# A change to a kernel

A Trainium2 kernel in raw Bass for eight cores. Each change is traced through the code before it is run; then its result is given, and at the end why.

## The inputs

From the reference program:

~~~python
kernel_name = 'mk_prb_d2_jaxref_1024_3c4736'
~~~

The reference program's inputs, by name, type and shape, before any split over the cores:

~~~text
L0_attn_x: float32 [8, 2048, 1024]
L0_attn_gamma: float32 [1024]
L0_attn_w_q: float32 [1024, 128]
L0_attn_w_kv: float32 [1024, 256]
L0_attn_w_out: float32 [128, 1024]
L0_ffn_Wr: float32 [1024, 8]
L0_ffn_br: float32 [8]
L0_ffn_W1: float32 [8, 1024, 4096]
L0_ffn_b1: float32 [8, 4096]
L0_ffn_W2: float32 [8, 4096, 1024]
L0_ffn_b2: float32 [8, 1024]
L1_attn_W_Q: float32 [32, 1024, 32]
L1_attn_W_K: float32 [32, 1024, 32]
L1_attn_W_V: float32 [2048, 1024, 1]
L1_attn_W_O: float32 [2048, 1, 1024]
L1_attn_b_Q: float32 [32, 32]
L1_attn_b_K: float32 [32, 32]
L1_attn_b_V: float32 [2048, 1]
L1_attn_virtual_k: float32 [16, 32, 32]
L1_attn_virtual_v: float32 [16, 2048, 1]
L1_ffn_W1: float32 [4096, 1024]
L1_ffn_b1: float32 [4096]
L1_ffn_W2: float32 [1024, 4096]
L1_ffn_b2: float32 [1024]
~~~

## The kernel

This version passes the check below. Parts that the changes do not touch are left out, as marked.

~~~python
import numpy as np
import ml_dtypes
from contextlib import ExitStack
import concourse.bass as bass
import concourse.mybir as mybir
from concourse.bass_utils import run_bass_kernel_spmd
F32 = mybir.dt.float32
BF16 = mybir.dt.bfloat16
I32 = mybir.dt.int32
U8 = mybir.dt.uint8
AX = mybir.AxisListType.X
OP = mybir.AluOpType
ACT = mybir.ActivationFunctionType
D = 1024
DT = 8
VKV = 16
# ... lines 17 to 20 left out
L1QSC = 32.0 ** -0.5
bfdt = ml_dtypes.bfloat16
SLOTS = 128
# ... lines 24 to 64 left out
CSHAPES = dict(ident32=(128, 128, F32), ident16=(128, 128, BF16),
# ... lines 66 to 72 left out
T = 2048
NT = T // 128
NCH = T // 512
def build():
# ... lines 77 to 89 left out
    wqf1 = dt("L1_WQ", [D, D], F32, kind="ExternalInput").ap()
    wkf1 = dt("L1_WK", [D, D], F32, kind="ExternalInput").ap()
# ... lines 92 to 96 left out
    vk1 = dt("L1_vk", [D, VKV], F32, kind="ExternalInput").ap()
    vv1_in = dt("L1_vv", [VKV, 2048], F32, kind="ExternalInput").ap()
# ... lines 99 to 105 left out
    sin_in = dt("c_sin", [128, T], F32, kind="ExternalInput").ap()
    cos_in = dt("c_cos", [128, T], F32, kind="ExternalInput").ap()
# ... lines 108 to 112 left out
    q_sc = dt("q_sc", [8, 128, T], BF16, kind="Internal").ap()
    k_sc = dt("k_sc", [8, 128, T + VKV], BF16, kind="Internal").ap()
    v_sc = dt("v_sc", [8, 128, NT + 1, 260], BF16, kind="Internal").ap()
# ... lines 116 to 121 left out
    def sbl(st, name, shape, ty, **kw):
        count[0] += 1
        return st.enter_context(nc.sbuf_tensor(f"{name}_{count[0]}", list(shape), ty, **kw))
    live_sems = []
    def sem(name):
        live_sems.append(nc.alloc_semaphore(name=name))
        return live_sems[-1]
# ... lines 129 to 133 left out
    xnT = sbl(st_xn, "xnT", (128, DT, T), BF16, side="right")
    acc = sbl(st_acc, "acc", (128, NT, D), F32, side="right")
    consts = {nm: sbl(es, "s_" + nm, (p_, f_), ty) for nm, (p_, f_, ty) in CSHAPES.items()}
# ... lines 137 to 142 left out
    bq_c = sbl(es, "bq_c", (128, 8), F32)
    bk_c = sbl(es, "bk_c", (128, 8), F32)
# ... lines 145 to 152 left out
    PS = [pA[:, 0:512], pA[:, 512:1024], pB[:, 0:512], pB[:, 512:1024],
          pC[:, 0:512], pC[:, 512:1024], pD[:, 0:512], pD[:, 512:1024]]
    PSB = [p.bitcast(BF16) for p in PS]
    ident32, ident16 = consts["ident32"], consts["ident16"]
    ones_row_bf, ones_row_f32 = consts["ones_row_bf"], consts["ones_row_f32"]
# ... lines 158 to 160 left out
        p_tr, v_ev, v_dr = sem("su_tr"), sem("su_ev"), sem("su_dr")
# ... lines 162 to 175 left out
                def _(sp):
                    for nm in CSHAPES:
                        sp.dma_start(out=consts[nm][:], in_=ci[nm]).then_inc(d_const, 16)
                    sp.wait_ge(v_z, 1)
                    nr = NTILE * SLOTS // 128
                    sp.dma_start(out=xs.rearrange("(p r) d -> p r d", p=128),
                                 in_=zrow[:].rearrange("p (o d) -> p o d", o=1).broadcast_to([128, nr, D])
                                 ).then_inc(d_z, 16)
                    sp.wait_ge(d_const, 16 * len(CSHAPES))
                    sp.wait_ge(d_z, 16)
                @block.gpsimd
                def _(pool):
                    pool.dma_start(out=graw[:], in_=g0).then_inc(d_par, 16)
                    pool.dma_start(out=wqf[:, :, 0:128],
                                   in_=wq0.rearrange("(a p) m -> p a m", p=128)).then_inc(d_par, 16)
                    pool.dma_start(out=wqf[:, :, 128:384],
                                   in_=wkv0.rearrange("(a p) m -> p a m", p=128)).then_inc(d_par, 16)
                    pool.dma_start(out=wrT[:], in_=wr0T.rearrange("e (a p) -> e a p", p=128)
                                   ).then_inc(d_par, 16)
                    pool.dma_start(out=bqrow[:, 0, :], in_=bq1).then_inc(d_par, 16)
                    pool.dma_start(out=bqrow[:, 1, :], in_=bk1).then_inc(d_par, 16)
                    pool.dma_start(out=b1frow[:], in_=b1_1).then_inc(d_par, 16)
                    pool.dma_start(out=br_b[:], in_=br0).then_inc(d_br, 16)
                    pool.wait_ge(d_br, 16)
                @block.tensor
                def _(pe):
                    pe.wait_ge(d_const, 16 * len(CSHAPES))
                    pe.wait_ge(d_par, 16 * 7)
                    for k, (src, dst, p_) in enumerate(todo):
                        if k >= 2:
                            pe.wait_ge(v_ev, k - 1)
                        pe.matmul(PS[k % 2][:, 0:p_], lhsT=src, rhs=ident32[0:p_, 0:p_],
                                  start=True, stop=True).then_inc(p_tr, 1)
                @block.vector
                def _(dve):
                    dve.memset(zrow[:], 0.0).then_inc(v_z, 1)
                    for k, (src, dst, p_) in enumerate(todo):
                        dve.wait_ge(p_tr, k + 1)
                        dve.tensor_copy(dst, PS[k % 2][:, 0:p_]).then_inc(v_ev, 1)
                    dve.wait_ge(d_par, 16 * 7)
                    dve.wait_ge(v_ev, len(todo))
                    for a in range(DT):
                        dve.tensor_scalar(out=wq_b[:, a, :], in0=wqf[:, a, 0:128],
                                          scalar1=gamma_c[:, a:a + 1], scalar2=QSC,
                                          op0=OP.mult, op1=OP.mult)
                        dve.tensor_scalar(out=wkv_b[:, a, :], in0=wqf[:, a, 128:384],
                                          scalar1=gamma_c[:, a:a + 1], scalar2=None, op0=OP.mult)
                    dve.tensor_copy(wr_b[:], wrtmp[:]).then_inc(v_dr, 1)
# ... lines 224 to 246 left out
                def _(sp):
                    for g in range(4):
                        sp.dma_start(out=acc[:, 4 * g:4 * g + 4, :], in_=srcv[:, 4 * g:4 * g + 4, :]
                                     ).then_inc(d_x[g], 16)
                    for i in range(NT):
                        if first:
                            sp.wait_ge(a_xn, i + 1)
                            sp.dma_start(out=xn_rows[i * 128:(i + 1) * 128, :], in_=xnb[:, i % 4, :]
                                         ).then_inc(d_st[i % 4], 16)
                        else:
                            sp.wait_ge(v_acc, i + 1)
                            sp.dma_start(out=o_out[i * 128:(i + 1) * 128, :], in_=acc[:, i, :]
                                         ).then_inc(d_st[i % 4], 16)
                    for j in range(4):
                        sp.wait_ge(d_st[j], 16 * NT // 4)
                if not first:
                    @block.gpsimd
                    def _(pool):
                        for i in range(NT):
                            if i >= 4:
                                pool.wait_ge(v_acc, i - 3)
                            pool.indirect_dma_start(
                                out=yg[:, i % 4, :], out_offset=None, in_=ys[:, :],
                                in_offset=bass.IndirectOffsetOnAxis(ap=slot_i[:, i:i + 1], axis=0)
                                ).then_inc(d_y[i % 4], 16)
# ... lines 272 to 365 left out
    def phase_l0_qkv(qT, kT, vT, S_full):
        p_q, v_q = sem("q_p"), sem("q_v")
        with nc.Block() as block:
            @block.tensor
            def _(pe):
                for c in range(NCH):
                    for wi in range(3):
                        g = c * 3 + wi
                        if g >= 4:
                            pe.wait_ge(v_q, g - 3)
                        for a in range(DT):
                            lhsT = wq_b[:, a, :] if wi == 0 else wkv_b[:, a, (wi - 1) * 128:wi * 128]
                            ins = pe.matmul(PS[g % 4], lhsT=lhsT, rhs=xnT[:, a, c * 512:(c + 1) * 512],
                                            start=(a == 0), stop=(a == DT - 1))
                        ins.then_inc(p_q, 1)
            @block.vector
            def _(dve):
                for c in range(NCH):
                    for wi in range(3):
                        g = c * 3 + wi
                        dve.wait_ge(p_q, g + 1)
                        dve.tensor_tensor(out=(qT, kT, vT)[wi][:, c * 512:(c + 1) * 512], in0=PS[g % 4],
                                          in1=S_full[:, c * 512:(c + 1) * 512],
                                          op=OP.mult).then_inc(v_q, 1)
    def phase_l0_state(qT, kT, vT, q_aug, q_tok, kvA, kvB, kvC):
        v_one, d_qa = sem("st_one"), sem("st_qa")
# ... lines 392 to 394 left out
        with ExitStack() as st:
# ... lines 396 to 401 left out
            with nc.Block() as block:
                @block.sync
                def _(sp):
                    for h in range(8):
                        sp.dma_start(out=q_aug[1:17, h, :], in_=qT[h * 16:(h + 1) * 16, :]
                                     ).then_inc(d_qa, 16)
                    sp.wait_ge(d_qa, 16 * 8)
                @block.vector
                def _(dve):
                    dve.memset(q_aug[0:1, :, :], 1.0)
                    dve.memset(k_tok[:, :, :, 0:1], 1.0)
                    dve.memset(v_tok[:, :, :, 0:1], 1.0).then_inc(v_one, 1)
# ... lines 414 to 423 left out
                    for i in range(NT):
# ... lines 425 to 430 left out
                        for j in range(16):
                            ins = dve.tensor_tensor(
                                out=kf2[:, i % 2, :, j * 16:(j + 1) * 16], in0=ksc[:],
                                in1=ksc[:, :, j:j + 1].broadcast_to([128, 8, 16]), op=OP.mult)
                        ins.then_inc(v_kf, 1)
                    for h in range(8):
                        for pi, (lo, hi, dst) in enumerate(parts):
                            g = h * 3 + pi
                            dve.wait_ge(p_kt, g + 1)
                            dve.tensor_copy(dst[:, h, :], PS[g % 2][0:(hi - lo), 0:17]).then_inc(v_kt, 1)
                @block.tensor
                def _(pe):
# ... lines 443 to 449 left out
                    pe.wait_ge(v_one, 1)
                    pe.wait_ge(v_tk, 3 * NT)
                    for i in range(NT):
                        pe.wait_ge(v_kf, i + 1)
                        for h in range(8):
                            pe.matmul(kvps[h][:, 0:17], lhsT=v_tok[:, i, h, :], rhs=k_tok[:, i, h, :],
                                      start=(i == 0), stop=False)
                            ins = pe.matmul(kvps[h][:, 17:273], lhsT=v_tok[:, i, h, :],
                                            rhs=kf2[:, i % 2, h, :], start=False, stop=(i == NT - 1))
                        ins.then_inc(p_kv, 1)
# ... lines 460 to 468 left out
                def _(act):
                    act.wait_ge(p_kv, NT)
                    for h in range(8):
                        act.copy(kvS[:, h, :], kvps[h]).then_inc(a_kv, 1)
    def phase_l0_out(q_aug, q_tok, kvA, kvB, kvC):
        d_wo, v_wz, v_qf, p_qt, v_qt = (sem("o_dwo"), sem("o_wz"), sem("o_vqf"), sem("o_pqt"), sem("o_vqt"))
        p_o, a_o, d_den = sem("o_po"), sem("o_ao"), [sem("o_dd0"), sem("o_dd1")]
        v_rc, p_b, v_sc, p_w, v_w = sem("o_rc"), sem("o_pb"), sem("o_sc"), sem("o_pw"), sem("o_vw")
        sel8 = consts["sel8"]
        with ExitStack() as st:
# ... lines 479 to 486 left out
            with nc.Block() as block:
                @block.gpsimd
                def _(pool):
                    pool.dma_start(out=wout2[1:17, :, :], in_=wo0.rearrange("(h e) m -> e h m", e=16),
                                   allow_slow_non_contiguous=True).then_inc(d_wo, 16)
                @block.sync
                def _(sp):
                    for g in range(8 * NCH):
                        sp.wait_ge(a_o, g + 1)
                        if g >= 8 and g % 8 == 0:
                            sp.wait_ge(v_rc, g // 8)
                        sp.dma_start(out=denL[g % 8:g % 8 + 1, :], in_=recS[0:1, g % 2, :]
                                     ).then_inc(d_den[g % 2], 16)
                @block.vector
                def _(dve):
                    dve.memset(wout2[0:1, :, :], 0.0).then_inc(v_wz, 1)
                    for c in range(NCH):
                        for jj in range(5):
                            if jj < 4:
# ... lines 506 to 513 left out
                                for j in range(16):
                                    ins = dve.tensor_tensor(
                                        out=qf2[:, jj % 2, :, j * 16:(j + 1) * 16], in0=qsc[:],
                                        in1=qsc[:, :, j:j + 1].broadcast_to([128, 8, 16]), op=OP.mult)
                                ins.then_inc(v_qf, 1)
# ... lines 519 to 535 left out
                        for h in range(8):
# ... lines 537 to 539 left out
                            dve.tensor_tensor(out=outS[:, h, :], in0=outS[:, h, :],
                                              in1=PS[4 + h % 2][0:17, :], op=OP.mult).then_inc(v_sc, 1)
                        for t in range(4):
                            for dch in range(2):
# ... lines 544 to 546 left out
                                dve.tensor_tensor(out=aslc, in0=aslc, in1=PS[6 + g % 2],
                                                  op=OP.add).then_inc(v_w, 1)
                @block.tensor
                def _(pe):
                    for c in range(NCH):
# ... lines 552 to 573 left out
                        for h in range(8):
                            g = 8 * c + h
                            if g >= 2:
                                pe.wait_ge(v_sc, g - 1)
                            pe.matmul(PS[4 + h % 2][0:17, :], lhsT=sel8[:, h * 17:(h + 1) * 17],
                                      rhs=recLb[:], start=True, stop=True).then_inc(p_b, 1)
                        pe.wait_ge(v_sc, 8 * (c + 1))
                        pe.wait_ge(d_wo, 16)
                        pe.wait_ge(v_wz, 1)
                        for t in range(4):
                            for dch in range(2):
# ... lines 585 to 587 left out
                                for h in range(8):
                                    ins = pe.matmul(PS[6 + g % 2], lhsT=outS[:, h, t * 128:(t + 1) * 128],
                                                    rhs=wout2[:, h, dch * 512:(dch + 1) * 512],
                                                    start=(h == 0), stop=(h == 7))
                                ins.then_inc(p_w, 1)
                @block.scalar
                def _(act):
                    for c in range(NCH):
                        for h in range(8):
                            g = 8 * c + h
                            act.wait_ge(p_o, g + 1)
                            if h == 0 and c >= 1:
                                act.wait_ge(p_w, 8 * c)
                            if g >= 2:
                                act.wait_ge(d_den[g % 2], 16 * (g // 2))
                            act.copy(outS[:, h, :], PS[2 + h % 2][0:17, :])
                            act.copy(recS[0:1, h % 2, :], PS[2 + h % 2][0:1, :]).then_inc(a_o, 1)
    def phase_route():
        d_rc, d_xr, d_sp = sem("r_dc"), sem("r_dxr"), sem("r_dsp")
        d_sc = [sem(f"r_dsc{j}") for j in range(4)]
        p_lg, v_df, a_ex, v_oh, p_rk, v_sl, v_tb = (sem("r_plg"), sem("r_vdf"), sem("r_aex"), sem("r_voh"),
                                                    sem("r_prk"), sem("r_vsl"), sem("r_vtb"))
        with ExitStack() as st:
# ... lines 611 to 635 left out
            with nc.Block() as block:
                @block.sync
                def _(sp):
                    for nm in RSHAPES:
                        sp.dma_start(out=rc[nm][:], in_=ci[nm]).then_inc(d_rc, 16)
                    sp.dma_start(out=xn_tok[:], in_=xn_rows.rearrange("(i p) d -> p i d", p=128)
                                 ).then_inc(d_xr, 16)
                    sp.dma_start(out=o_out.rearrange("(i p) d -> p i d", p=128), in_=acc[:]).then_inc(d_sp, 16)
                    sp.wait_ge(d_sp, 16)
                @block.tensor
                def _(pe):
                    for i in range(NT):
# ... lines 648 to 651 left out
                        ins = pe.matmul(psl, lhsT=ones_row_bf[:], rhs=br_b[:], start=False, stop=True)
                    ins.then_inc(p_lg, 1)
# ... lines 654 to 662 left out
                    for i in range(NT):
                        ins = pe.matmul(PS[2][:, 0:8], lhsT=rc["ones_sq_bf"][:], rhs=ohb[:, i, :],
                                        start=(i == 0), stop=(i == NT - 1))
                    ins.then_inc(p_rk, 1)
                @block.scalar
                def _(act):
                    act.wait_ge(v_df, 1)
                    act.activation(ex[:], df[:], ACT.Exp).then_inc(a_ex, 1)
                @block.vector
                def _(dve):
# ... lines 673 to 742 left out
                    dve.tensor_scalar(out=etab_i[0:1, 2, :], in0=et[0:1, 1:NTILE + 1], scalar1=16384.0, scalar2=None,
                                      op0=OP.mult).then_inc(v_tb, 1)
                @block.gpsimd
                def _(pool):
                    pool.wait_ge(d_xr, 16)
                    pool.wait_ge(v_sl, 1)
                    for i in range(NT):
                        if i >= 4:
                            pool.wait_ge(d_sc[i % 4], 16 * (i // 4))
                        pool.indirect_dma_start(
                            out=xs[:, :], out_offset=bass.IndirectOffsetOnAxis(ap=slot_i[:, i:i + 1], axis=0),
                            in_=xn_tok[:, i, :], in_offset=None).then_inc(d_sc[i % 4], 16)
                    for j in range(4):
                        pool.wait_ge(d_sc[j], 16 * NT // 4)
    def phase_moe():
# ... lines 758 to 764 left out
        with ExitStack() as st:
# ... lines 766 to 789 left out
            with nc.Block() as block:
# ... lines 791 to 856 left out
                def _(pe):
                    def turn(t):
# ... lines 859 to 863 left out
                        for a in range(DT):
                            ins = pe.transpose(PSB[3][:, a * 128:(a + 1) * 128],
                                               xr[:, t % 2, a * 128:(a + 1) * 128], ident16[:])
                        ins.then_inc(p_x, 1)
                    turn(0)
                    for u in range(8 * NTILE + 1):
                        if u < 8 * NTILE:
# ... lines 871 to 876 left out
                            for f in range(4):
                                for a in range(DT):
                                    ins = pe.matmul(PS[u % 3][:, f * SLOTS:(f + 1) * SLOTS],
                                                    lhsT=W1b[:, c, a, f * 128:(f + 1) * 128],
                                                    rhs=xsT[:, t % 2, a, :], start=(a == 0), stop=(a == DT - 1))
                            ins.then_inc(p_1, 1)
                        if u >= 1:
# ... lines 884 to 891 left out
                            for dch in range(2):
# ... lines 893 to 896 left out
                                for f in range(4):
                                    ins = pe.matmul(ps, lhsT=h[:, w % 3, f, :],
                                                    rhs=W2b[:, c, f, dch * 512:(dch + 1) * 512],
                                                    start=False, stop=(c == 7 and f == 3))
                                ins.then_inc(p_2, 1)
                            if c == 3 and t + 1 < NTILE:
                                turn(t + 1)
                            if t == 4 and c == 0:
                                pe.wait_ge(v_rd, 1)
                                pe.matmul(PS[3][:, 0:2], lhsT=consts["ones_sq_f32"][:], rhs=redc[:, 32:34],
                                          start=True, stop=True).then_inc(p_rd, 1)
                @block.scalar
                def _(act):
                    for u in range(8 * NTILE):
                        t, c = u // 8, u % 8
                        if c == 0:
                            act.wait_ge(d_b1[t % 2], 16 * (t // 2 + 1))
                        if u >= 3:
                            act.wait_ge(p_2, 2 * (u - 2))
                        act.wait_ge(p_1, u + 1)
                        for f in range(4):
                            ins = act.activation(h[:, u % 3, f, :], PS[u % 3][:, f * SLOTS:(f + 1) * SLOTS],
                                                 ACT.Relu, bias=b1t[:, t % 2, 4 * c + f:4 * c + f + 1])
                        ins.then_inc(a_1, 1)
                        if u < 32:
                            act.wait_ge(d_t[u % 2], 16 * (u // 2 + 1))
                            if u >= 1:
                                act.wait_ge(a_ab, u)
                            act.activation(ttmp[:], wbuf[:, u % 2, :], ACT.Abs,
                                           accum_out=redc[:, u:u + 1]).then_inc(a_ab, 1)
                @block.vector
                def _(dve):
                    def take(t):
# ... lines 930 to 932 left out
                        dve.tensor_copy(xsT[:, t % 2, :, :], PSB[3].rearrange("p (a s) -> p a s", a=DT)
                                        ).then_inc(v_x, 1)
                    take(0)
                    for t in range(NTILE):
                        if t == 4:
                            dve.wait_ge(a_ab, 32)
                            dve.tensor_reduce(redc[:, 32:33], redc[:, 0:16], AX, OP.add)
                            dve.tensor_reduce(redc[:, 33:34], redc[:, 16:32], AX, OP.add).then_inc(v_rd, 1)
                            dve.wait_ge(p_rd, 1)
                            dve.tensor_scalar(out=thr[:, :, 0], in0=PS[3][:, 0:2], scalar1=1.0 / float(1024 * 4096),
                                              scalar2=1e-8, op0=OP.mult, op1=OP.max)
                            dve.drain()
                            dve.tensor_scalar(out=thr[:, :, 0], in0=thr[:, :, 0], scalar1=0.5, scalar2=None,
                                              op0=OP.mult)
                            dve.drain()
                            dve.tensor_scalar(out=thr[:, :, 1], in0=thr[:, :, 0], scalar1=-1.0, scalar2=None,
                                              op0=OP.mult).then_inc(v_th, 1)
# ... lines 950 to 960 left out
                            dve.tensor_scalar(out=ttmp[:], in0=wbuf[:, u % 2, :], scalar1=thr[:, wi, 1:2],
                                              scalar2=None, op0=OP.is_lt)
                            if k >= 2:
                                dve.wait_ge(d_ts[k % 2], 16 * (k // 2))
                            dve.drain()
                            dve.scalar_tensor_tensor(out=tbuf[:, k % 2, :], in0=wbuf[:, u % 2, :],
                                                     scalar=thr[:, wi, 0:1], in1=ttmp[:], op0=OP.is_gt,
                                                     op1=OP.subtract).then_inc(v_tt, 1)
                        for k in range(2):
                            dve.wait_ge(p_2, 16 * t + 14 + k + 1)
                            if t >= 2 and k == 0:
# ... lines 972 to 1120 stand in the diff
        d_w1 = [sem(f"x_dw1{s}") for s in range(2)]
        d_wo = [sem(f"x_dwo{j}") for j in range(6)]
        d_den, d_o = [sem("x_dd0"), sem("x_dd1")], [sem("x_do0"), sem("x_do1")]
        v_sh, p_s, a_e, v_m, p_v = sem("x_vsh"), sem("x_ps"), sem("x_ae"), sem("x_vm"), sem("x_pv")
        v_zc, v_rc, p_rb, v_zn = sem("x_vzc"), sem("x_vrc"), sem("x_prb"), sem("x_vzn")
        p_1, a_1, p_o, v_o, p_wf = sem("x_p1"), sem("x_a1"), sem("x_po"), sem("x_vo"), sem("x_pwf")
        def units(c):
            full = [[(k, 128, 0, 0, 512, None)] for k in range(4 * c)]
            return full + [[(4 * c, 128, 0, 0, 512, 16)], [(4 * c + 1, 128, 0, 112, 400, 0)],
                           [(4 * c + 2, 128, 0, 240, 272, 0), (4 * c + 3, 128, 272, 368, 144, 0),
                            (4 * c + 4, VKV, 416, 496, 16, 0)]]
# ... lines 1132 to 1151 left out
        def piece(c, m):
            if c >= 1:
                if m < 32:
                    return "scale", m, 0, 1
# ... lines 1156 to 1159 left out
        with ExitStack() as st:
            kg = sbl(st, "kg", (128, 2, T + VKV), BF16)
# ... lines 1162 to 1166 left out
            w1p = sbl(st, "w1p", (128, 2, DT, 256), BF16)
            wout = sbl(st, "wout", (128, 48, 512), BF16)
            b2r1 = sbl(st, "b2r1", (1, D), BF16)
# ... lines 1170 to 1177 left out
            SC = [pA, pB]
            ZB = [pC[:, 0:512], pC[:, 512:1024]]
            FB = [pD[:, 0:512], pD[:, 512:1024]]
            with nc.Block() as block:
                @block.sync
                def _(sp):
                    def load_group(n):
                        c, a2 = n // 8, n % 8
                        b = n % 2
                        nk = 4 * c + 5
                        if n >= 2:
                            cp, gp = (n - 2) // 8, (n - 2) % 8
                            sp.wait_ge(p_v, 2 * (step_no(cp, 2 * gp + 1, 4 * cp + 2) + 1))
                        w = T + VKV if c == NCH - 1 else nk * 128
                        sp.dma_start(out=kg[:, b, 0:w], in_=k_sc[a2, :, 0:w]).then_inc(d_k[b], 16)
                        sp.dma_start(out=qg[:, b, :], in_=q_sc[a2, :, c * 512:(c + 1) * 512]).then_inc(d_q[b], 16)
                        sp.dma_start(out=vg[:, b, 0:nk, :], in_=v_sc[a2, :, 0:nk, :]).then_inc(d_v[b], 16)
# ... lines 1195 to 1197 left out
                    for n in range(32):
                        c, a2 = n // 8, n % 8
# ... lines 1200 to 1209 left out
                def _(pool):
# ... lines 1211 to 1228 left out
                    def store_out(c, g):
# ... lines 1230 to 1232 left out
                        pool.dma_start(out=o_out[r0:r0 + 128, (g // 4) * 512:(g // 4 + 1) * 512],
                                       in_=stg[:, n % 2, :], accum_op=OP.add).then_inc(d_o[n % 2], 16)
# ... lines 1235 to 1259 left out
                def _(pe):
                    def between_one(c, m):
# ... lines 1262 to 1271 left out
                        elif kind == "out":
# ... lines 1273 to 1280 left out
                            if i < 32:
                                ins = pe.matmul(FB[k % 2], lhsT=hbuf[:, i, qt * 128:(qt + 1) * 128],
                                                rhs=wout[:, i, :], start=(i == 0), stop=False)
                            elif i < 48:
                                ins = pe.matmul(FB[k % 2],
# ... lines 1286 to 1290 left out
                            if qt == 3 and i % 8 == 7 and i < 48:
                                ins.then_inc(p_wf, 1)
                        else:
# ... lines 1294 to 1300 left out
                            ins = pe.matmul(FB[k % 2], lhsT=w1p[:, (k // 2) % 2, i, (k % 2) * 128:(k % 2 + 1) * 128],
                                            rhs=xnT[:, i, c * 512:(c + 1) * 512], start=(i == 0), stop=(i == 7))
                            if i == 7:
                                ins.then_inc(p_1, 1)
                    def scores(s):
# ... lines 1306 to 1312 left out
                        for hh in range(2):
                            hb = 64 * (pair % 2) + 32 * hh
                            for k, rows, col, q0, nq, mk in units(c)[u]:
                                ins = pe.matmul(SC[s % 2][0:rows, hh * 512 + col:hh * 512 + col + nq],
# ... lines 1317 to 1319 left out
                            ins.then_inc(p_s, 1)
                    def values(s):
# ... lines 1322 to 1328 left out
                        for hh in range(2):
# ... lines 1330 to 1333 left out
                            for j, (k, rows, col, q0, nq, mk) in enumerate(segs):
                                ins = pe.matmul(ZB[hh][0:65, q0:q0 + nq],
# ... lines 1336 to 1338 left out
                            ins.then_inc(p_v, 1)
# ... lines 1340 to 1349 left out
                def _(act):
                    def gelu(c, k):
# ... lines 1352 to 1354 left out
                        act.activation(hbuf[:, k, :], FB[k % 2], ACT.Gelu, bias=b1c1[:, k:k + 1]).then_inc(a_1, 1)
                    act.wait_ge(v_sh, 1)
                    for s in range(NS):
# ... lines 1358 to 1360 left out
                        if s >= 2:
                            act.wait_ge(p_v, 2 * s - 2)
                        act.activation(expT[:, s % 2, :, 0:w], SC[s % 2].rearrange("p (h n) -> p h n", h=2)[:, :, 0:w],
                                       ACT.Exp, bias=shcol[:]).then_inc(a_e, 1)
# ... lines 1365 to 1375 left out
                def _(dve):
                    def take_values(c, pair):
                        for hh in range(2):
                            h = 2 * pair + hh
                            g = 32 * c + h
                            dve.wait_ge(p_v, 2 * step_no(c, pair, 4 * c + 2) + hh + 1)
# ... lines 1382 to 1395 left out
                    def take_between(c, m):
# ... lines 1397 to 1399 left out
                        if kind == "scale":
                            dve.wait_ge(p_rb, 32 * (c - 1) + k + 1)
                            z_ = zT[64 * (k % 2):64 * (k % 2) + 64, (c - 1) % 2, k // 2, :]
                            dve.tensor_tensor(out=z_, in0=z_, in1=FB[k % 2][0:64, :], op=OP.mult).then_inc(v_zn, 1)
# ... lines 1404 to 1411 left out
                    for s in range(NS):
# ... lines 1413 to 1416 left out
                        for k, rows, col, q0, nq, mk in segs:
                            e_ = expT[0:rows, s % 2, :, col:col + min(nq, 128 - mk)]
                            m_ = s_mask[0:rows, mk:min(mk + nq, 128)]
                            ins = dve.tensor_tensor(
                                out=e_, in0=e_, in1=m_.rearrange("p (o n) -> p o n", o=1)
                                .broadcast_to([rows, 2, min(nq, 128 - mk)]), op=OP.mult)
                        if segs:
                            ins.then_inc(v_m, 1)
# ... lines 1425 to 1430 left out
    with es:
        phase_setup()
        with ExitStack() as st_S:
            S_full = sbl(st_S, "S_full", (128, T), F32, side="right")
            phase_layernorm("n0", x_in, True, S_full)
            st_l0 = ExitStack()
            q_aug = sbl(st_l0, "q_aug", (17, 8, T), BF16)
# ... lines 1438 to 1441 left out
            st_qkv = ExitStack()
            qT = sbl(st_qkv, "qT", (128, T), BF16)
            kT = sbl(st_qkv, "kT", (128, T), BF16)
            vT = sbl(st_qkv, "vT", (128, T), BF16)
# ... lines 1446 to 1449 left out
            phase_l0_out(q_aug, q_tok, kvA, kvB, kvC)
        phase_route()
        st_acc.close()
        st_xn.close()
        st_w0.close()
        recycle_sems()
        phase_moe()
        recycle_sems()
        st_acc2, st_xn2 = ExitStack(), ExitStack()
        xnT = sbl(st_xn2, "xnT", (128, DT, T), BF16, side="right")
        acc = sbl(st_acc2, "acc", (128, NT, D), F32, side="right")
# ... lines 1461 to 1471 stand in the diff
    return nc
def flat(a):
    return np.ascontiguousarray(a, dtype=np.float32).reshape(-1)
def host_inputs(inputs, T=2048):
    f32 = np.float32
    c = host_constants(T)
    WQ = np.ascontiguousarray(
        inputs["L1_attn_W_Q"].reshape(8, 4, 1024, 32).transpose(2, 0, 1, 3).reshape(1024, 1024))
    WK = np.ascontiguousarray(
        inputs["L1_attn_W_K"].reshape(8, 4, 1024, 32).transpose(2, 0, 1, 3).reshape(1024, 1024))
    WV = np.ascontiguousarray(inputs["L1_attn_W_V"][:, :, 0].T)
# ... lines 1483 to 1489 left out
    base = {
# ... lines 1491 to 1494 left out
        "L0_WrT": np.ascontiguousarray(inputs["L0_ffn_Wr"].T, dtype=f32),
# ... lines 1496 to 1508 left out
        "c_sin": c["sin"][:, :T], "c_cos": c["cos"][:, :T],
# ... lines 1510 to 1521 left out
    for i in range(8):
        m = dict(base)
        m["x"] = np.ascontiguousarray(x[i, :T, :])
        in_maps.append(m)
    return in_maps
def kernel(**inputs):
    T = 2048
    nc = build()
    in_maps = host_inputs(inputs, T=T)
# ... lines 1531 to 1533 left out
~~~

## The check

Each version is built for the chip and then run in the instruction-level simulator with its race detector on. The run must end, and the outputs must be finite and agree with the reference within bounds. A version can fail by a data race, a semaphore race, a deadlock, NaN or inf, wrong values, a read of memory that it has not written, or a refusal by the build. The simulator fills memory that was never written with NaN and refuses most reads of bytes that still belong to an earlier tile.

## Change 1, to the kernel above

~~~diff
--- before.py
+++ after.py
@@ -972,149 +972,157 @@
                                 dve.wait_ge(d_y[t % 2], 16 * (t // 2))
                             dve.tensor_copy(yst[:, t % 2, k * 512:(k + 1) * 512], PS[4 + 2 * (t % 2) + k]
                                             ).then_inc(v_y, 1)
-    def phase_l1_qk(qrotT, krotT):
-        d_sc, d_w, d_vk, d_qk = sem("k_dsc"), sem("k_dw"), sem("k_dvk"), sem("k_dqk")
-        p_pq, v_ev, p_fl, v_ro = sem("k_pq"), sem("k_ev"), sem("k_fl"), sem("k_ro")
+    def phase_l1_qk(WVb, bv_r):
+        d_sc, d_wq, d_wk, d_vk, d_qk, d_vs = (sem("k_dsc"), sem("k_dwq"), sem("k_dwk"), sem("k_dvk"), sem("k_dqk"),
+                                            sem("k_dvs"))
+        d_bv, d_wv = sem("v_dbv"), [sem("v_dw0"), sem("v_dw1")]
+        v_bq, p_pq, a_ev, p_fl, v_ro = sem("k_vbq"), sem("k_pq"), sem("k_ev"), sem("k_fl"), sem("k_ro")
         items = [(w_, a2_, c_) for w_ in range(2) for a2_ in range(8) for c_ in range(NCH)]
         nit = len(items)
         with ExitStack() as st:
+            rotT = sbl(st, "rotT", (128, 4, T), BF16)
+            vkT = sbl(st, "vkT", (128, 8, VKV), BF16)
             sincos = sbl(st, "sincos", (128, 2, T), BF16)
-            Wb = sbl(st, "Wqk", (128, DT, D), BF16)
-            qb = sbl(st, "qb", (128, 2, 512), BF16)
-            rt1 = sbl(st, "rt1", (128, 512), BF16)
-            rt2 = sbl(st, "rt2", (128, 512), BF16)
-            with nc.Block() as block:
-                @block.gpsimd
-                def _(pool):
-                    pool.dma_start(out=sincos[:, 0, :], in_=sin_in).then_inc(d_sc, 16)
-                    pool.dma_start(out=sincos[:, 1, :], in_=cos_in).then_inc(d_sc, 16)
-                    pool.dma_start(out=Wb[:], in_=wqf1.rearrange("(a p) m -> p a m", p=128)).then_inc(d_w, 16)
-                    pool.dma_start(out=krotT[:, :, T:T + VKV], in_=vk1.rearrange("(a p) m -> p a m", p=128),
-                                   allow_slow_non_contiguous=True).then_inc(d_vk, 16)
-                    pool.wait_ge(p_pq, nit // 2)
-                    pool.wait_ge(d_w, 16)
-                    pool.dma_start(out=Wb[:], in_=wkf1.rearrange("(a p) m -> p a m", p=128)).then_inc(d_w, 16)
-                    pool.wait_ge(d_vk, 16)
-                @block.sync
-                def _(sp):
-                    for a2 in range(8):
-                        sp.wait_ge(v_ro, 4 * (a2 + 1))
-                        sp.dma_start(out=q_sc[a2, :, :], in_=qrotT[:, a2, :]).then_inc(d_qk, 16)
-                    sp.wait_ge(d_vk, 16)
-                    for a2 in range(8):
-                        sp.wait_ge(v_ro, 32 + 4 * (a2 + 1))
-                        sp.dma_start(out=k_sc[a2, :, :], in_=krotT[:, a2, :]).then_inc(d_qk, 16)
-                    sp.wait_ge(d_qk, 16 * 16)
-                @block.tensor
-                def _(pe):
-                    for p in range(nit + 1):
-                        if p < nit:
-                            which, a2, c = items[p]
-                            pe.wait_ge(d_w, 16 * (which + 1))
-                            if p >= 2:
-                                pe.wait_ge(v_ev, p - 1)
-                            for a in range(DT):
-                                ins = pe.matmul(PS[p % 2], lhsT=Wb[:, a, a2 * 128:(a2 + 1) * 128],
-                                                rhs=xnT[:, a, c * 512:(c + 1) * 512],
-                                                start=(a == 0), stop=(a == DT - 1))
-                            ins.then_inc(p_pq, 1)
-                        if p >= 1:
-                            pe.wait_ge(v_ev, p)
-                            if p >= 3:
-                                pe.wait_ge(v_ro, p - 2)
-                            pe.matmul(PS[2 + (p - 1) % 2], lhsT=consts["pflip"][:], rhs=qb[:, (p - 1) % 2, :],
-                                      start=True, stop=True).then_inc(p_fl, 1)
-                @block.vector
-                def _(dve):
-                    dve.wait_ge(d_sc, 32)
-                    for p in range(nit + 1):
-                        if p < nit:
-                            which, a2, c = items[p]
-                            dve.wait_ge(p_pq, p + 1)
-                            dve.drain()
-                            if which == 0:
-                                dve.tensor_scalar(out=qb[:, p % 2, :], in0=PS[p % 2],
-                                                  scalar1=bq_c[:, a2:a2 + 1], scalar2=L1QSC,
-                                                  op0=OP.add, op1=OP.mult).then_inc(v_ev, 1)
-                            else:
-                                dve.tensor_scalar(out=qb[:, p % 2, :], in0=PS[p % 2],
-                                                  scalar1=bk_c[:, a2:a2 + 1], scalar2=None,
-                                                  op0=OP.add).then_inc(v_ev, 1)
-                        if p >= 1:
-                            which, a2, c = items[p - 1]
-                            dve.wait_ge(p_fl, p)
-                            dve.drain()
-                            dve.tensor_tensor(out=rt1[:], in0=qb[:, (p - 1) % 2, :],
-                                              in1=sincos[:, 1, c * 512:(c + 1) * 512], op=OP.mult)
-                            dve.tensor_tensor(out=rt2[:], in0=PS[2 + (p - 1) % 2],
-                                              in1=sincos[:, 0, c * 512:(c + 1) * 512], op=OP.mult)
-                            dve.drain()
-                            dve.tensor_tensor(out=(qrotT if which == 0 else krotT)[:, a2, c * 512:(c + 1) * 512],
-                                              in0=rt1[:], in1=rt2[:], op=OP.add).then_inc(v_ro, 1)
-    def phase_l1_v(v_ext):
-        d_bv, d_vv, d_w, d_vs = sem("v_dbv"), sem("v_dvv"), sem("v_dw"), sem("v_dvs")
-        v_one, p_v, v_ev = sem("v_one"), sem("v_p"), sem("v_ev")
-        with ExitStack() as st:
-            WVb = sbl(st, "WVb", (128, DT, 1024), BF16)
-            bv_r = sbl(st, "bv_r", (1, 2048), BF16)
+            Wq = sbl(st, "Wq", (128, DT, D), BF16)
+            Wk = sbl(st, "Wk", (128, DT, D), BF16)
+            bqs = sbl(st, "bqs", (128, 8), F32)
+            qb = sbl(st, "qb", (128, 4, 512), BF16)
+            rt1 = sbl(st, "rt1", (128, 2, 512), BF16)
+            rt2 = sbl(st, "rt2", (128, 2, 512), BF16)
             wv_r = wvf1.rearrange("(a p) m -> p a m", p=128)
             with nc.Block() as block:
                 @block.gpsimd
                 def _(pool):
+                    pool.dma_start(out=Wq[:], in_=wqf1.rearrange("(a p) m -> p a m", p=128)).then_inc(d_wq, 16)
+                    pool.dma_start(out=sincos[:, 0, :], in_=sin_in).then_inc(d_sc, 16)
+                    pool.dma_start(out=sincos[:, 1, :], in_=cos_in).then_inc(d_sc, 16)
+                    pool.dma_start(out=Wk[:], in_=wkf1.rearrange("(a p) m -> p a m", p=128)).then_inc(d_wk, 16)
+                    pool.dma_start(out=vkT[:], in_=vk1.rearrange("(a p) m -> p a m", p=128),
+                                   allow_slow_non_contiguous=True).then_inc(d_vk, 16)
                     pool.dma_start(out=bv_r[:], in_=bv1).then_inc(d_bv, 16)
-                    pool.dma_start(out=WVb[:], in_=wv_r[:, :, 0:1024]).then_inc(d_w, 16)
-                    pool.wait_ge(v_one, 1)
-                    pool.dma_start(out=v_ext[0:VKV, NT, :, 0:64],
-                                   in_=vv1_in.rearrange("v (h r) -> v h r", h=32)).then_inc(d_vv, 16)
-                    pool.wait_ge(p_v, 2 * NT)
-                    pool.wait_ge(d_w, 16)
-                    pool.dma_start(out=WVb[:], in_=wv_r[:, :, 1024:2048]).then_inc(d_w, 16)
-                    pool.wait_ge(d_vv, 16)
+                    for half in range(2):
+                        pool.dma_start(out=WVb[:, half, :, :], in_=wv_r[:, :, half * 1024:(half + 1) * 1024]
+                                       ).then_inc(d_wv[half], 16)
+                    pool.wait_ge(d_vk, 16)
+                    pool.wait_ge(d_bv, 16)
+                    for half in range(2):
+                        pool.wait_ge(d_wv[half], 16)
                 @block.sync
                 def _(sp):
-                    for half in range(2):
-                        for kvt in range(NT):
-                            sp.wait_ge(v_ev, 2 * (half * NT + kvt) + 2)
-                            sp.dma_start(out=v_sc[4 * half:4 * half + 4, :, kvt, :].rearrange("g p m -> p g m"),
-                                         in_=v_ext[:, kvt, 16 * half:16 * half + 16, :]
-                                         .rearrange("p (g h) m -> p g (h m)", g=4)).then_inc(d_vs, 16)
-                    sp.wait_ge(d_vv, 16)
-                    sp.dma_start(out=v_sc[:, :, NT, :].rearrange("g p m -> p g m"),
-                                 in_=v_ext[:, NT, :, :].rearrange("p (g h) m -> p g (h m)", g=8)).then_inc(d_vs, 16)
-                    sp.wait_ge(d_vs, 16 * (2 * NT + 1))
+                    sp.wait_ge(d_vk, 16)
+                    sp.dma_start(out=k_sc[:, :, T:T + VKV].rearrange("g p m -> p g m"), in_=vkT[:],
+                                 allow_slow_non_contiguous=True).then_inc(d_vs, 16)
+                    for g in range(16):
+                        sp.wait_ge(v_ro, 4 * (g + 1))
+                        dst = q_sc[g, :, :] if g < 8 else k_sc[g - 8, :, 0:T]
+                        sp.dma_start(out=dst, in_=rotT[:, g % 4, :]).then_inc(d_qk, 16)
+                    sp.wait_ge(d_qk, 16 * 16)
+                    sp.wait_ge(d_vs, 16)
                 @block.tensor
                 def _(pe):
-                    pe.wait_ge(d_bv, 16)
-                    for half in range(2):
-                        pe.wait_ge(d_w, 16 * (half + 1))
-                        for kvt in range(NT):
-                            for hc2 in range(2):
-                                g = (half * NT + kvt) * 2 + hc2
-                                hc = half * 2 + hc2
-                                bk = 4 + g % 4
-                                if g >= 4:
-                                    pe.wait_ge(v_ev, g - 3)
-                                for a in range(DT):
-                                    pe.matmul(PS[bk], lhsT=xnT[:, a, kvt * 128:(kvt + 1) * 128],
-                                              rhs=WVb[:, a, hc2 * 512:(hc2 + 1) * 512],
-                                              start=(a == 0), stop=False)
-                                pe.matmul(PS[bk], lhsT=ones_row_bf[:], rhs=bv_r[0:1, hc * 512:(hc + 1) * 512],
-                                          start=False, stop=True).then_inc(p_v, 1)
+                    for p in range(nit + 2):
+                        if p < nit:
+                            which, a2, c = items[p]
+                            pe.wait_ge(d_wk if which else d_wq, 16)
+                            if p >= 4:
+                                pe.wait_ge(a_ev, p - 3)
+                            for a in range(DT):
+                                ins = pe.matmul(PS[p % 4], lhsT=(Wk if which else Wq)[:, a, a2 * 128:(a2 + 1) * 128],
+                                                rhs=xnT[:, a, c * 512:(c + 1) * 512],
+                                                start=(a == 0), stop=(a == DT - 1))
+                            ins.then_inc(p_pq, 1)
+                        if p >= 2:
+                            f = p - 2
+                            pe.wait_ge(a_ev, f + 1)
+                            if f >= 4:
+                                pe.wait_ge(v_ro, f - 3)
+                            pe.matmul(PS[4 + f % 4], lhsT=consts["pflip"][:], rhs=qb[:, f % 4, :],
+                                      start=True, stop=True).then_inc(p_fl, 1)
+                @block.scalar
+                def _(act):
+                    act.wait_ge(v_bq, 1)
+                    for p in range(nit):
+                        which, a2, c = items[p]
+                        act.wait_ge(p_pq, p + 1)
+                        if p >= 4:
+                            act.wait_ge(v_ro, p - 3)
+                        if which == 0:
+                            act.activation(qb[:, p % 4, :], PS[p % 4], ACT.Identity, bias=bqs[:, a2:a2 + 1],
+                                           scale=L1QSC).then_inc(a_ev, 1)
+                        else:
+                            act.activation(qb[:, p % 4, :], PS[p % 4], ACT.Identity,
+                                           bias=bk_c[:, a2:a2 + 1]).then_inc(a_ev, 1)
                 @block.vector
                 def _(dve):
-                    dve.memset(v_ext[:], 0.0)
-                    dve.drain()
-                    dve.memset(v_ext[:, :, :, 64:65], 1.0).then_inc(v_one, 1)
-                    dve.drain()
-                    for half in range(2):
-                        for kvt in range(NT):
-                            for hc2 in range(2):
-                                g = (half * NT + kvt) * 2 + hc2
-                                hc = half * 2 + hc2
-                                dve.wait_ge(p_v, g + 1)
-                                dve.tensor_copy(v_ext[:, kvt, hc * 8:(hc + 1) * 8, 0:64],
-                                                PS[4 + g % 4].rearrange("p (h r) -> p h r", h=8)
-                                                ).then_inc(v_ev, 1)
+                    dve.tensor_scalar(out=bqs[:], in0=bq_c[:], scalar1=L1QSC, scalar2=None,
+                                      op0=OP.mult).then_inc(v_bq, 1)
+                    dve.wait_ge(d_sc, 32)
+                    for p in range(nit):
+                        which, a2, c = items[p]
+                        g = 8 * which + a2
+                        dve.wait_ge(a_ev, p + 1)
+                        dve.tensor_tensor(out=rt1[:, p % 2, :], in0=qb[:, p % 4, :],
+                                          in1=sincos[:, 1, c * 512:(c + 1) * 512], op=OP.mult)
+                        dve.wait_ge(p_fl, p + 1)
+                        dve.tensor_tensor(out=rt2[:, p % 2, :], in0=PS[4 + p % 4],
+                                          in1=sincos[:, 0, c * 512:(c + 1) * 512], op=OP.mult)
+                        if c == 0 and g >= 4:
+                            dve.wait_ge(d_qk, 16 * (g - 3))
+                        dve.drain()
+                        dve.tensor_tensor(out=rotT[:, g % 4, c * 512:(c + 1) * 512], in0=rt1[:, p % 2, :],
+                                          in1=rt2[:, p % 2, :], op=OP.add).then_inc(v_ro, 1)
+    def phase_l1_v(WVb, bv_r, v_ext):
+        d_vv, d_vs = sem("v_dvv"), sem("v_dvs")
+        v_one, p_v, v_ev = sem("v_one"), sem("v_p"), sem("v_ev")
+        with nc.Block() as block:
+            @block.gpsimd
+            def _(pool):
+                pool.wait_ge(v_one, 1)
+                pool.dma_start(out=v_ext[0:VKV, NT, :, 0:64],
+                               in_=vv1_in.rearrange("v (h r) -> v h r", h=32)).then_inc(d_vv, 16)
+                pool.wait_ge(d_vv, 16)
+            @block.sync
+            def _(sp):
+                for half in range(2):
+                    for kvt in range(NT):
+                        sp.wait_ge(v_ev, 2 * (half * NT + kvt) + 2)
+                        sp.dma_start(out=v_sc[4 * half:4 * half + 4, :, kvt, :].rearrange("g p m -> p g m"),
+                                     in_=v_ext[:, kvt, 16 * half:16 * half + 16, :]
+                                     .rearrange("p (g h) m -> p g (h m)", g=4)).then_inc(d_vs, 16)
+                sp.wait_ge(d_vv, 16)
+                sp.dma_start(out=v_sc[:, :, NT, :].rearrange("g p m -> p g m"),
+                             in_=v_ext[:, NT, :, :].rearrange("p (g h) m -> p g (h m)", g=8)).then_inc(d_vs, 16)
+                sp.wait_ge(d_vs, 16 * (2 * NT + 1))
+            @block.tensor
+            def _(pe):
+                for half in range(2):
+                    for kvt in range(NT):
+                        for hc2 in range(2):
+                            g = (half * NT + kvt) * 2 + hc2
+                            hc = half * 2 + hc2
+                            bk = 4 + g % 4
+                            if g >= 4:
+                                pe.wait_ge(v_ev, g - 3)
+                            for a in range(DT):
+                                pe.matmul(PS[bk], lhsT=xnT[:, a, kvt * 128:(kvt + 1) * 128],
+                                          rhs=WVb[:, half, a, hc2 * 512:(hc2 + 1) * 512],
+                                          start=(a == 0), stop=False)
+                            pe.matmul(PS[bk], lhsT=ones_row_bf[:], rhs=bv_r[0:1, hc * 512:(hc + 1) * 512],
+                                      start=False, stop=True).then_inc(p_v, 1)
+            @block.vector
+            def _(dve):
+                dve.memset(v_ext[:, NT, :, :], 0.0)
+                dve.drain()
+                dve.memset(v_ext[:, :, :, 64:65], 1.0).then_inc(v_one, 1)
+                for half in range(2):
+                    for kvt in range(NT):
+                        for hc2 in range(2):
+                            g = (half * NT + kvt) * 2 + hc2
+                            hc = half * 2 + hc2
+                            dve.wait_ge(p_v, g + 1)
+                            dve.tensor_copy(v_ext[:, kvt, hc * 8:(hc + 1) * 8, 0:64],
+                                            PS[4 + g % 4].rearrange("p (h r) -> p h r", h=8)
+                                            ).then_inc(v_ev, 1)
     def phase_l1_mix():
         d_k, d_q, d_v = [[sem(f"x_{n}{s}") for s in range(2)] for n in ("dk", "dq", "dv")]
         d_mk, d_sel, d_b2 = sem("x_dmk"), sem("x_dsel"), sem("x_db2")
@@ -1461,11 +1469,11 @@
         phase_layernorm("n1", o_out, False, None)
         st_acc2.close()
         with ExitStack() as st_l1:
-            qrotT = sbl(st_l1, "qrotT", (128, 8, T), BF16)
-            krotT = sbl(st_l1, "krotT", (128, 8, T + VKV), BF16)
+            WVb = sbl(st_l1, "WVb", (128, 2, DT, 1024), BF16)
+            bv_r = sbl(st_l1, "bv_r", (1, 2048), BF16)
+            phase_l1_qk(WVb, bv_r)
             v_ext = sbl(st_l1, "v_ext", (128, NT + 1, 32, 65), BF16)
-            phase_l1_qk(qrotT, krotT)
-            phase_l1_v(v_ext)
+            phase_l1_v(WVb, bv_r, v_ext)
         recycle_sems()
         phase_l1_mix()
         st_xn2.close()
~~~

### Trace

1. Hunks in order.
   - Hunk A, `phase_l1_qk`: takes `WVb, bv_r`; new buffers `rotT` (4 slots), `vkT`, `Wq`, `Wk`, `bqs`, a four-slot `qb`, two-slot `rt1`/`rt2`; PSUM banks 0–3 for projections and 4–7 for flips; the PSUM-to-`qb` step moves from vector to scalar; semaphores `d_wq d_wk d_vs d_bv d_wv v_bq a_ev` are new, and `d_qk` gains intermediate waits.
   - Hunk B, `phase_l1_v`: `WVb` is read as `[:, half, a, ...]`, loads are moved out, the zero memset shrinks to slot NT, and a drain goes.
   - Hunk C, the driver: `WVb` and `bv_r` are allocated first, and `v_ext` after the qk phase.

2. Space. Per partition the qk phase holds `WVb` 32 KiB, `bv_r` 4, `rotT` 16, `vkT` 0.25, `sincos` 8, `Wq` 16, `Wk` 16, `qb` 4, `rt1` and `rt2` 2 each, about 100 KiB. The old allocation held `qrotT` 32, `krotT` 32.25, `v_ext` about 69 and `Wqk` 16 together, with more besides. Demand falls, so nothing is to be summed further.

3. Weight loads. `Wq`, `sincos`, `Wk`, `vkT`, `bv_r` and both `WVb` halves are issued from gpsimd, where casting from F32 to BF16 is allowed. Readers: PE waits `d_wk if which else d_wq` at 16, one DMA each; vector waits `d_sc` at 32, the total of its two. `d_wv[half]` has one DMA each. Each of these waits needs every increment on its semaphore. `WVb` and `bv_r` are complete before the block ends, by gpsimd's own waits.

4. PE and scalar, banks 0–3. Item 0 writes bank 0; item 4 waits `a_ev` at 1, so scalar has read item 0. Last item 63 waits `a_ev` 60, item 59 read from bank 3. Scalar reads bank `p % 4` after `p_pq` p+1. Is `qb` slot p%4 free when rewritten? At p=4 scalar waits `v_ro` 1, and vector item 0 comes after `p_fl` 1, so both the flip and the `rt1` read of that slot are over. Closed by `act.wait_ge(v_ro, p - 3)`.

5. Flips, banks 4–7. At f=4 PE waits `v_ro` 1; the `rt2` read of bank 4 by item 0 precedes that add. Trips run to p=65, f=63, with `a_ev` 64, the last increment. All in bounds. The operands for scalar are legal: PSUM in, bf16 SBUF out, `bqs` as a [128,1] bias. The value is scale*x + scale*bias, equal to the old (x+bias)*scale, and `v_bq` orders `bqs` before scalar.

6. Vector scratch. `rt1[p%2]` and `rt2[p%2]` are read by the add after `dve.drain()`, which answers the Trainium skill's VectorE page, where a same-engine read after write without a fence may be stale. The next write of that slot is two items later, past another drain.

7. `rotT` reuse. Sync does, for g from 0 to 15: `sp.wait_ge(v_ro, 4 * (g + 1))`, then a DMA from `rotT[:, g % 4, :]` with `.then_inc(d_qk, 16)`. Vector does `if c == 0 and g >= 4: dve.wait_ge(d_qk, 16 * (g - 3))`. Could the count be reached without the DMA that reads the slot?
   - g=4: vector has finished items 0–15, so `v_ro` is 16 and sync may have issued DMAs 0, 1, 2 and 3. Sync waits on nothing of `d_qk` between them.
   - The wait is for 16. DMA 0 must have finished reading slot 0. With DMAs 0–3 in flight, the 16 may be made of, say, 10 increments of DMA 0 and 6 of DMA 1.
   - g=8: wait for 80, with DMAs 0–7 possibly issued, of which 0–3 are bounded only by the same kind of count.
   - g=15: wait for 192, with DMAs up to 14 issued.

8. Does queue order rescue that? All sixteen are on sync. The Trainium skill's DMA page says that a DMA runs on up to 16 engines that finish independently, completion is not FIFO per issuing engine, and two in-flight DMAs sharing a semaphore can let an intermediate wait pass early. It asks for one semaphore per in-flight slot. No other wait bounds this: vector's next add depends on `a_ev`, `p_fl` and `d_qk` only, and sync's next issue on `v_ro` only.

9. Comparison with passing lines. `d_st[i % 4]`, `d_sc[i % 4]` and `d_den[g % 2]` split semaphores by slot; the removed `d_qk` was awaited only at its total, 256. Here it has intermediate thresholds with up to four transfers outstanding. So the wait can be met by different increments, and the vector add into `rotT[:, g % 4]` can overlap the DMA still reading it. Timing in one run may well be kind, as four items take long beside one 512 KiB store, but the ordering is not given.

10. `vkT` and `k_sc`. Sync waits `d_vk` 16, then writes columns T to T+16; the rotated stores write 0 to T. Disjoint, and `d_vs` 16 is awaited. Same bytes as the old `krotT` tail.

11. `phase_l1_v`. Does anything read unwritten `v_ext`? Slots 0–15, columns 0–63 come from `tensor_copy`, column 64 from the ones memset, slot 16 from the zero memset and the `vv` DMA. Sync reads slot kvt after `v_ev` 2*(half*NT+kvt)+2; the ones memset is earlier in vector's FIFO than that copy, and the two write disjoint columns, so the missing drain costs nothing. The `vv` DMA waits `v_one`. PE reads `WVb[:, half, a, hc2*512:...]` of width 1024, in range.

12. Deadlock. In `phase_l1_qk` gpsimd issues everything before its waits; vector's `d_qk` wait at group g needs only `v_ro` 4(g-3), long past. No cycle appears.

13. Weighing. One fault stands: the shared `d_qk` waited on at intermediate counts. It is an ambiguous wait first, and a possible overwrite of `rotT` second. The ambiguity exists whatever the timing, first at g=4, so the forecast is a semaphore race reported there, with a data race on `rotT` as the nearest alternative.

Verdict before the run: it fails with a semaphore race (chance of passing: 9 in 100).

### Result

The version failed with a semaphore race.

~~~text
SemaphoreRace: DVE (I-17237) waits for semaphore $129 k_dqk >= 16, which can be met by SP (I-16083) (incremented it to 16) and also by SP (I-16089) (incremented it to 64): on hardware the wait may pass after either.
~~~

## Trying a fix

Step 7 found it. The threshold 16 belongs to the DVE wait at g=4. SP's I-16083 is the store for g=0, and I-16089, reaching 64, is the fourth, for g=3. Each `rotT` slot needs its own semaphore, so that a count names one slot's stores.

~~~diff
--- before.py
+++ after.py
@@ -974,6 +974,6 @@
                                             ).then_inc(v_y, 1)
     def phase_l1_qk(WVb, bv_r):
-        d_sc, d_wq, d_wk, d_vk, d_qk, d_vs = (sem("k_dsc"), sem("k_dwq"), sem("k_dwk"), sem("k_dvk"), sem("k_dqk"),
-                                            sem("k_dvs"))
+        d_sc, d_wq, d_wk, d_vk, d_vs = (sem("k_dsc"), sem("k_dwq"), sem("k_dwk"), sem("k_dvk"), sem("k_dvs"))
+        d_qk = [sem(f"k_dqk{j}") for j in range(4)]
         d_bv, d_wv = sem("v_dbv"), [sem("v_dw0"), sem("v_dw1")]
         v_bq, p_pq, a_ev, p_fl, v_ro = sem("k_vbq"), sem("k_pq"), sem("k_ev"), sem("k_fl"), sem("k_ro")
@@ -1016,6 +1016,7 @@
                         sp.wait_ge(v_ro, 4 * (g + 1))
                         dst = q_sc[g, :, :] if g < 8 else k_sc[g - 8, :, 0:T]
-                        sp.dma_start(out=dst, in_=rotT[:, g % 4, :]).then_inc(d_qk, 16)
-                    sp.wait_ge(d_qk, 16 * 16)
+                        sp.dma_start(out=dst, in_=rotT[:, g % 4, :]).then_inc(d_qk[g % 4], 16)
+                    for j in range(4):
+                        sp.wait_ge(d_qk[j], 16 * 4)
                     sp.wait_ge(d_vs, 16)
                 @block.tensor
@@ -1068,5 +1069,5 @@
                                           in1=sincos[:, 0, c * 512:(c + 1) * 512], op=OP.mult)
                         if c == 0 and g >= 4:
-                            dve.wait_ge(d_qk, 16 * (g - 3))
+                            dve.wait_ge(d_qk[g % 4], 16 * (g // 4))
                         dve.drain()
                         dve.tensor_tensor(out=rotT[:, g % 4, c * 512:(c + 1) * 512], in0=rt1[:, p % 2, :],
~~~

At g=4 the slot's count must reach 16, and at g=15 it must reach 48. Store g cannot start before `v_ro` reaches 4(g+1), hence after the wait that covers store g-4, so each slot has one store in flight. Sync's final waits total 64 per slot. Three more semaphores are needed, which should fit. The larger risk is a fault that the first message hid, perhaps in `phase_l1_v`, where a drain was dropped. Chance of passing: 88 in 100.

The patched version passed the check.

The pass confirms that per-slot counts close the reported race, and that no second fault showed in the check, `phase_l1_v` included; the patched version was not run on a chip. It cures the fault: a slot's wait counts only that slot's stores. Stores of different slots may still overlap, so nothing of the change is given up beyond three more semaphores. No other printed wait of the two phases needs the same repair.

## Why change 1 failed

The rule is the one that step 8 takes from the Trainium skill's DMA page: a count reached part-way does not tell which of the transfers in flight has landed. Before the change `qrotT` and `krotT` kept all eight groups each, no slot was rewritten, and `d_qk` was awaited only at its total.

A chip may be harmed too: the add could overwrite a slot still being read, putting wrong rows in `q_sc` or `k_sc`. Not run.

The trace in hindsight. The forecast was right. Steps 7 and 8 decided it, and their counts hold on a recount: 16 at g=4, 80 at g=8, 192 at g=15. Step 9's "up to four transfers outstanding" is a bound at g=4 only: the earlier counts do not show that any one store has ended, so more can be outstanding at the later waits, up to eight at g=8, as step 7 allows. The result settles step 13's doubt over which report comes first: the semaphore race. The overwrite of `rotT` that it puts second is a consequence of the same fault, and the patched version removes both. Step 11's view of the dropped drain in `phase_l1_v` agrees with the pass, since the patched version leaves that code as it was.

To carry over. Where several DMAs increment one semaphore, check each wait for less than their total: a DMA that the count leaves out is safe if its increments are ordered after the wait, or after the increments that the wait counts. Where they are ordered after neither, as in this ring of slots, add that order, or split the semaphore, here one per slot with one DMA in flight on each.
